# Layer-1 weight loading split by part behind the gathers, index load moved to the sync queue, layer 1 regrouped into two parts and a longer tail, and new engine orders and bank table

A Trainium2 kernel in raw Bass, reviewed for correctness before it was run.

## The reference

~~~python
import numpy as np
import jax
import jax.numpy as jnp
def _softmax(x, axis=-1):
    return jax.nn.softmax(x, axis=axis)
def _gelu(x):
    return jax.nn.gelu(x, approximate=True)
def _silu(x):
    return jax.nn.silu(x)
def _sigmoid(x):
    return jax.nn.sigmoid(x)
def _layernorm(x, axis=-1, eps=1e-05):
    m = jnp.mean(x, axis=axis, keepdims=True)
    v = jnp.var(x, axis=axis, keepdims=True)
    return (x - m) / jnp.sqrt(v + eps)
def _scatter_add(tgt, idx, src, axis=0):
    return tgt.at[idx].add(src)
def _segment_sum(src, seg, n):
    return jax.ops.segment_sum(src, seg, n)
kernel_name = 'mk_dlrm_tower_d1_rec_r8_0eab2f'
def setup_inputs(seed: int=0):
    np.random.seed(seed)
    _w = jnp.asarray
    def _rec_inputs():
        import jax
        import jax.numpy as jnp
        _tk = jax.random.key(seed)
        dense_ctx = jax.random.normal(jax.random.fold_in(_tk, 190), (512, 16), jnp.float32)
        ids = jnp.stack([jax.random.randint(jax.random.fold_in(_tk, 200 + f), (512,), 0, v, jnp.int32) for f, v in enumerate([1250, 1250, 125000, 12500, 12500, 125000, 12500, 12500, 12500, 1000, 1250, 1000, 1000, 1250, 1000, 12500, 125000, 12500, 12500, 1250, 12500, 125000, 1250, 1000, 12500, 125000, 1250, 1000, 1000, 1250, 1250, 125000, 12500, 1000, 1000, 1000, 1250, 1250, 12500, 1250])], axis=1)
        tbl_0 = 0.05 * jax.random.normal(jax.random.fold_in(_tk, 500 + 0), (1250, 32), jnp.float32)
        tbl_1 = 0.05 * jax.random.normal(jax.random.fold_in(_tk, 500 + 1), (1250, 32), jnp.float32)
        tbl_2 = 0.05 * jax.random.normal(jax.random.fold_in(_tk, 500 + 2), (125000, 32), jnp.float32)
        tbl_3 = 0.05 * jax.random.normal(jax.random.fold_in(_tk, 500 + 3), (12500, 32), jnp.float32)
        tbl_4 = 0.05 * jax.random.normal(jax.random.fold_in(_tk, 500 + 4), (12500, 32), jnp.float32)
        tbl_5 = 0.05 * jax.random.normal(jax.random.fold_in(_tk, 500 + 5), (125000, 32), jnp.float32)
        tbl_6 = 0.05 * jax.random.normal(jax.random.fold_in(_tk, 500 + 6), (12500, 32), jnp.float32)
        tbl_7 = 0.05 * jax.random.normal(jax.random.fold_in(_tk, 500 + 7), (12500, 32), jnp.float32)
        tbl_8 = 0.05 * jax.random.normal(jax.random.fold_in(_tk, 500 + 8), (12500, 32), jnp.float32)
        tbl_9 = 0.05 * jax.random.normal(jax.random.fold_in(_tk, 500 + 9), (1000, 32), jnp.float32)
        tbl_10 = 0.05 * jax.random.normal(jax.random.fold_in(_tk, 500 + 10), (1250, 32), jnp.float32)
        tbl_11 = 0.05 * jax.random.normal(jax.random.fold_in(_tk, 500 + 11), (1000, 32), jnp.float32)
        tbl_12 = 0.05 * jax.random.normal(jax.random.fold_in(_tk, 500 + 12), (1000, 32), jnp.float32)
        tbl_13 = 0.05 * jax.random.normal(jax.random.fold_in(_tk, 500 + 13), (1250, 32), jnp.float32)
        tbl_14 = 0.05 * jax.random.normal(jax.random.fold_in(_tk, 500 + 14), (1000, 32), jnp.float32)
        tbl_15 = 0.05 * jax.random.normal(jax.random.fold_in(_tk, 500 + 15), (12500, 32), jnp.float32)
        tbl_16 = 0.05 * jax.random.normal(jax.random.fold_in(_tk, 500 + 16), (125000, 32), jnp.float32)
        tbl_17 = 0.05 * jax.random.normal(jax.random.fold_in(_tk, 500 + 17), (12500, 32), jnp.float32)
        tbl_18 = 0.05 * jax.random.normal(jax.random.fold_in(_tk, 500 + 18), (12500, 32), jnp.float32)
        tbl_19 = 0.05 * jax.random.normal(jax.random.fold_in(_tk, 500 + 19), (1250, 32), jnp.float32)
        tbl_20 = 0.05 * jax.random.normal(jax.random.fold_in(_tk, 500 + 20), (12500, 32), jnp.float32)
        tbl_21 = 0.05 * jax.random.normal(jax.random.fold_in(_tk, 500 + 21), (125000, 32), jnp.float32)
        tbl_22 = 0.05 * jax.random.normal(jax.random.fold_in(_tk, 500 + 22), (1250, 32), jnp.float32)
        tbl_23 = 0.05 * jax.random.normal(jax.random.fold_in(_tk, 500 + 23), (1000, 32), jnp.float32)
        tbl_24 = 0.05 * jax.random.normal(jax.random.fold_in(_tk, 500 + 24), (12500, 32), jnp.float32)
        tbl_25 = 0.05 * jax.random.normal(jax.random.fold_in(_tk, 500 + 25), (125000, 32), jnp.float32)
        tbl_26 = 0.05 * jax.random.normal(jax.random.fold_in(_tk, 500 + 26), (1250, 32), jnp.float32)
        tbl_27 = 0.05 * jax.random.normal(jax.random.fold_in(_tk, 500 + 27), (1000, 32), jnp.float32)
        tbl_28 = 0.05 * jax.random.normal(jax.random.fold_in(_tk, 500 + 28), (1000, 32), jnp.float32)
        tbl_29 = 0.05 * jax.random.normal(jax.random.fold_in(_tk, 500 + 29), (1250, 32), jnp.float32)
        tbl_30 = 0.05 * jax.random.normal(jax.random.fold_in(_tk, 500 + 30), (1250, 32), jnp.float32)
        tbl_31 = 0.05 * jax.random.normal(jax.random.fold_in(_tk, 500 + 31), (125000, 32), jnp.float32)
        tbl_32 = 0.05 * jax.random.normal(jax.random.fold_in(_tk, 500 + 32), (12500, 32), jnp.float32)
        tbl_33 = 0.05 * jax.random.normal(jax.random.fold_in(_tk, 500 + 33), (1000, 32), jnp.float32)
        tbl_34 = 0.05 * jax.random.normal(jax.random.fold_in(_tk, 500 + 34), (1000, 32), jnp.float32)
        tbl_35 = 0.05 * jax.random.normal(jax.random.fold_in(_tk, 500 + 35), (1000, 32), jnp.float32)
        tbl_36 = 0.05 * jax.random.normal(jax.random.fold_in(_tk, 500 + 36), (1250, 32), jnp.float32)
        tbl_37 = 0.05 * jax.random.normal(jax.random.fold_in(_tk, 500 + 37), (1250, 32), jnp.float32)
        tbl_38 = 0.05 * jax.random.normal(jax.random.fold_in(_tk, 500 + 38), (12500, 32), jnp.float32)
        tbl_39 = 0.05 * jax.random.normal(jax.random.fold_in(_tk, 500 + 39), (1250, 32), jnp.float32)
        _rk = jax.random.fold_in(_tk, 7)
        W_top1 = 0.0354441 * jax.random.normal(jax.random.fold_in(_tk, 801), (796, 512), jnp.float32)
        W_top2 = 0.0441942 * jax.random.normal(jax.random.fold_in(_tk, 802), (512, 256), jnp.float32)
        W_top3 = 0.0625 * jax.random.normal(jax.random.fold_in(_tk, 803), (256, 1), jnp.float32)
        b_top1 = jnp.zeros((512,), jnp.float32)
        b_top2 = jnp.zeros((256,), jnp.float32)
        return (dense_ctx, ids, tbl_0, tbl_1, tbl_2, tbl_3, tbl_4, tbl_5, tbl_6, tbl_7, tbl_8, tbl_9, tbl_10, tbl_11, tbl_12, tbl_13, tbl_14, tbl_15, tbl_16, tbl_17, tbl_18, tbl_19, tbl_20, tbl_21, tbl_22, tbl_23, tbl_24, tbl_25, tbl_26, tbl_27, tbl_28, tbl_29, tbl_30, tbl_31, tbl_32, tbl_33, tbl_34, tbl_35, tbl_36, tbl_37, tbl_38, tbl_39, W_top1, b_top1, W_top2, b_top2, W_top3)
    dense_ctx, ids, tbl_0, tbl_1, tbl_2, tbl_3, tbl_4, tbl_5, tbl_6, tbl_7, tbl_8, tbl_9, tbl_10, tbl_11, tbl_12, tbl_13, tbl_14, tbl_15, tbl_16, tbl_17, tbl_18, tbl_19, tbl_20, tbl_21, tbl_22, tbl_23, tbl_24, tbl_25, tbl_26, tbl_27, tbl_28, tbl_29, tbl_30, tbl_31, tbl_32, tbl_33, tbl_34, tbl_35, tbl_36, tbl_37, tbl_38, tbl_39, W_top1, b_top1, W_top2, b_top2, W_top3 = _rec_inputs()
    def _L0_rec_setup():
        import jax, jax.numpy as jnp
        import numpy as np
        NUM_FIELDS = 40
        _I_IDX, _J_IDX = np.triu_indices(NUM_FIELDS, k=1)
        key = jax.random.key(seed)
        k1, k2 = jax.random.split(key)
        batch, num_fields, embed_dim = (1024, NUM_FIELDS, 32)
        num_interactions = num_fields * (num_fields - 1) // 2
        embeddings = jax.random.normal(k1, (batch, num_fields, embed_dim), dtype=jnp.float32)
        W = jax.random.normal(k2, (num_interactions, embed_dim, embed_dim), dtype=jnp.float32)
        return {'embeddings': embeddings, 'W': W}
    _L0_rec_all = _L0_rec_setup()
    _L0_rec_in = {k: v for k, v in _L0_rec_all.items() if k in ('W',)}
    del _L0_rec_all
    return {'dense_ctx': dense_ctx, 'ids': ids, 'tbl_0': tbl_0, 'tbl_1': tbl_1, 'tbl_2': tbl_2, 'tbl_3': tbl_3, 'tbl_4': tbl_4, 'tbl_5': tbl_5, 'tbl_6': tbl_6, 'tbl_7': tbl_7, 'tbl_8': tbl_8, 'tbl_9': tbl_9, 'tbl_10': tbl_10, 'tbl_11': tbl_11, 'tbl_12': tbl_12, 'tbl_13': tbl_13, 'tbl_14': tbl_14, 'tbl_15': tbl_15, 'tbl_16': tbl_16, 'tbl_17': tbl_17, 'tbl_18': tbl_18, 'tbl_19': tbl_19, 'tbl_20': tbl_20, 'tbl_21': tbl_21, 'tbl_22': tbl_22, 'tbl_23': tbl_23, 'tbl_24': tbl_24, 'tbl_25': tbl_25, 'tbl_26': tbl_26, 'tbl_27': tbl_27, 'tbl_28': tbl_28, 'tbl_29': tbl_29, 'tbl_30': tbl_30, 'tbl_31': tbl_31, 'tbl_32': tbl_32, 'tbl_33': tbl_33, 'tbl_34': tbl_34, 'tbl_35': tbl_35, 'tbl_36': tbl_36, 'tbl_37': tbl_37, 'tbl_38': tbl_38, 'tbl_39': tbl_39, 'W_top1': W_top1, 'b_top1': b_top1, 'W_top2': W_top2, 'b_top2': b_top2, 'W_top3': W_top3, 'L0_rec_W': _L0_rec_in['W']}
def reference(dense_ctx, ids, tbl_0, tbl_1, tbl_2, tbl_3, tbl_4, tbl_5, tbl_6, tbl_7, tbl_8, tbl_9, tbl_10, tbl_11, tbl_12, tbl_13, tbl_14, tbl_15, tbl_16, tbl_17, tbl_18, tbl_19, tbl_20, tbl_21, tbl_22, tbl_23, tbl_24, tbl_25, tbl_26, tbl_27, tbl_28, tbl_29, tbl_30, tbl_31, tbl_32, tbl_33, tbl_34, tbl_35, tbl_36, tbl_37, tbl_38, tbl_39, W_top1, b_top1, W_top2, b_top2, W_top3, L0_rec_W):
    import jax
    import jax.numpy as jnp
    def _L0_rec_ref(embeddings, W):
        import jax, jax.numpy as jnp
        import numpy as np
        NUM_FIELDS = 40
        _I_IDX, _J_IDX = np.triu_indices(NUM_FIELDS, k=1)
        vi = embeddings[:, _I_IDX, :]
        vj = embeddings[:, _J_IDX, :]
        return jnp.einsum('bke,kef,bkf->bk', vi, W, vj)
    e = jnp.stack([tbl_0[ids[:, 0]], tbl_1[ids[:, 1]], tbl_2[ids[:, 2]], tbl_3[ids[:, 3]], tbl_4[ids[:, 4]], tbl_5[ids[:, 5]], tbl_6[ids[:, 6]], tbl_7[ids[:, 7]], tbl_8[ids[:, 8]], tbl_9[ids[:, 9]], tbl_10[ids[:, 10]], tbl_11[ids[:, 11]], tbl_12[ids[:, 12]], tbl_13[ids[:, 13]], tbl_14[ids[:, 14]], tbl_15[ids[:, 15]], tbl_16[ids[:, 16]], tbl_17[ids[:, 17]], tbl_18[ids[:, 18]], tbl_19[ids[:, 19]], tbl_20[ids[:, 20]], tbl_21[ids[:, 21]], tbl_22[ids[:, 22]], tbl_23[ids[:, 23]], tbl_24[ids[:, 24]], tbl_25[ids[:, 25]], tbl_26[ids[:, 26]], tbl_27[ids[:, 27]], tbl_28[ids[:, 28]], tbl_29[ids[:, 29]], tbl_30[ids[:, 30]], tbl_31[ids[:, 31]], tbl_32[ids[:, 32]], tbl_33[ids[:, 33]], tbl_34[ids[:, 34]], tbl_35[ids[:, 35]], tbl_36[ids[:, 36]], tbl_37[ids[:, 37]], tbl_38[ids[:, 38]], tbl_39[ids[:, 39]]], axis=1)
    z = _L0_rec_ref(e, L0_rec_W)
    z = z.reshape(z.shape[0], -1)
    h = jnp.concatenate([z, dense_ctx], axis=1)
    h = jnp.maximum(h @ W_top1 + b_top1, 0.0)
    h = jnp.maximum(h @ W_top2 + b_top2, 0.0)
    y = h @ W_top3
    return y
_drawn_inputs = setup_inputs
def setup_inputs(seed=0):
    import zlib
    import numpy as np
    out = dict(_drawn_inputs(seed))
    spreads = {'b_top1': (0.0, 0.1), 'b_top2': (0.0, 0.1)}
    factors = {}
    for name, (base, spread) in spreads.items():
        noise = np.random.default_rng([zlib.crc32(name.encode()), seed]).standard_normal(out[name].shape)
        drawn = base * np.exp(spread * noise) if base else spread * noise
        out[name] = jnp.asarray(drawn.astype(out[name].dtype))
    for name, factor in factors.items():
        out[name] = (out[name] * factor).astype(out[name].dtype)
    return out
~~~

## The kernel before

This version passed the check below.

~~~python
from contextlib import ExitStack
import concourse.bass as bass
import numpy as np
from concourse import mybir
F32 = mybir.dt.float32
BF16 = mybir.dt.bfloat16
F16 = mybir.dt.float16
I32 = mybir.dt.int32
ALU = mybir.AluOpType
ACT = mybir.ActivationFunctionType
P = 128
BATCH = 512
CHUNKS = BATCH // P
FIELDS = 40
DIM = 32
SLOTS = P // DIM
COLUMNS = P // DIM
QUADS = FIELDS // SLOTS
CTX = 16
HID1, HID2 = 512, 256
M1, M2 = HID1 // P, HID2 // P
VOCAB = [1250, 1250, 125000, 12500, 12500, 125000, 12500, 12500, 12500, 1000, 1250, 1000, 1000, 1250, 1000,
         12500, 125000, 12500, 12500, 1250, 12500, 125000, 1250, 1000, 12500, 125000, 1250, 1000, 1000, 1250,
         1250, 125000, 12500, 1000, 1000, 1000, 1250, 1250, 12500, 1250]
HOT_VOCABS = [1000, 1000, 1250, 1250]
HOT_ROWS = P
HOT_AT = [0, 1, 3, 5]
HOTS = SLOTS * len(HOT_AT)
def quads():
    left = list(range(FIELDS))
    hot = []
    for vocab in HOT_VOCABS:
        fields = [f for f in left if VOCAB[f] == vocab][:SLOTS]
        hot.append(fields)
        left = [f for f in left if f not in fields]
    made = [left[i:i + SLOTS] for i in range(0, len(left), SLOTS)]
    return [hot.pop(0) if q in HOT_AT else made.pop(0) for q in range(QUADS)]
QUAD_FIELDS = quads()
GATHERED_AT = [q for q in range(QUADS) if q not in HOT_AT]
HOT_TILES = [-(-v // HOT_ROWS) for v in HOT_VOCABS]
MAX_TILES = max(HOT_TILES)
SPREADS = 2 * len(HOT_AT)
FIRST_ONE_HOT = [sum(HOT_TILES[:h]) for h in range(len(HOT_TILES) + 1)]
PIECES = 3
GROUPS = [(slots, stream) for stream in range(QUADS) for slots in range(stream + 1)]
PAIRS_WITHIN = [(1, 0), (2, 0), (3, 1), (0, 3), (1, 2), (2, 3)]
OPS = [(g, half) for g, (slots, stream) in enumerate(GROUPS) for half in range(1 if slots == stream else 2)]
NOPS = len(OPS)
OPS_OF = [[o for o, (of, _) in enumerate(OPS) if of == g] for g in range(len(GROUPS))]
TILES = 2 * NOPS
LAST = NOPS - 1
GROUP = DIM // SLOTS
ZTILE = SLOTS * GROUP
ZTILES = -(-TILES // ZTILE)
CTX_ROW = 2 * SLOTS
assert NOPS % 2 == 0 and TILES - ZTILE * (ZTILES - 1) == CTX_ROW and CTX_ROW + CTX <= DIM
RING_BANKS = 7
RING_P = 8
RING_ONE_HOT = 6
RING_TABLE = 3
RING_HOT = 2
RING_COPY = 4
PARTS = [(0, 1), (2, 3), (4,)]
TAIL = (5, 6)
TENSOR_ORDER = ("iillllllilllilllllmllmmtlllmlsllslmlllmmssmsmmstslmlllmlslmlllmmlsmssmssmstmsmsmm1mssmssm1mstmmsmssm"
                "1msmsm1mstmsmmssmssm1mssm1mssm1mtmmssmssm1mssmssms1m11msssmm1s")
BANKS = ("0240624304042065202024024024660240240240240206420242064024026403042402460242026406204024020640241422"
         "4642604204246024024604320402462301")
VECTOR_ORDER = ("rooooorooooooooooroowwwwooowworwwwwwwwwwooowwwowowwwwwwwwwwwwwwwwwwwwwwwwwwwwwwwwwwwwwwwwwwwwwwwwwww"
                "wwwawwwwaawwwwwawwwwwwwaawawwwa")
SCALAR_ORDER = ("IIoIIIIILIoLoLooLooLooozLcccLzc1cLcc1zc1c1ccLcczcccccLcccczcccczc")
POOL_OPS = [77, 78, 80, 85, 87, 93, 98]
COPIED_OPS = [28, 32, 34, 37, 45, 47, 48, 54, 56, 60, 62, 64, 67, 69, 73, 75, 81, 84, 89, 92]
SCALAR_ONE_HOTS = [4, 17, 21, 23, 25, 27, 30, 31, 34, 35]
def z_place(t):
    return t // ZTILE, t % SLOTS, t % ZTILE // SLOTS
def in_order(letters, queues):
    order = [queues[letter].pop(0) for letter in letters]
    assert not any(queues.values())
    return order
ALL_COPIED = sorted(POOL_OPS + COPIED_OPS)
HOT_STEPS = [(h, t) for h in range(len(HOT_AT)) for t in range(HOT_TILES[h])]
PE_STEPS = in_order(TENSOR_ORDER, {
    "i": [("spread", h) for h in range(len(HOT_AT))],
    "l": [("hot", step) for step in HOT_STEPS],
    "t": [("turn", q) for q in GATHERED_AT],
    "m": [("map", g) for g in range(len(GROUPS))],
    "s": [("sum", b) for b in range(NOPS // 2 - 1)],
    "1": [("layer1", (part, m)) for part in range(len(PARTS)) for m in range(M1)],
})
LANDINGS = [HOT_AT[what[0]] if kind == "hot" else what for kind, what in PE_STEPS
            if kind == "turn" or kind == "hot" and what[1] == 0]
DVE_STEPS = in_order(VECTOR_ORDER, {
    "r": [("pieces", h) for h in range(len(HOT_AT))],
    "o": [("one_hot", step) for n, step in enumerate(HOT_STEPS) if n not in SCALAR_ONE_HOTS],
    "w": [("weight", o) for o in range(NOPS) if o not in POOL_OPS],
    "a": [("save1", (part, m)) for part in range(1, len(PARTS)) for m in range(M1)],
})
ACT_STEPS = in_order(SCALAR_ORDER, {
    "I": [("ids16", (h, half)) for h in range(len(HOT_AT)) for half in range(2)],
    "o": [("one_hot", HOT_STEPS[n]) for n in SCALAR_ONE_HOTS],
    "L": [("land", q) for q in LANDINGS],
    "c": [("copy", o) for o in ALL_COPIED],
    "z": [("save_z", k) for k in range(ZTILES - 1)],
    "1": [("save1", (0, m)) for m in range(M1)],
})
def bank_users():
    digits = [int(digit) for digit in BANKS]
    banks, before, last = {}, {}, {}
    for step in PE_STEPS + [("tail", m) for m in range(M1)]:
        kind, what = step
        if kind == "sum" or kind == "hot" and what[1]:
            continue
        size = 2 if kind in ("spread", "map") else 1
        uses = 2 if kind == "spread" else len(OPS_OF[what]) if kind == "map" else 1
        banks[step] = [digits.pop(0) for _ in range(uses)]
        own = [(i, bank) for i, low in enumerate(banks[step]) for bank in range(low, low + size)]
        before[step] = list(dict.fromkeys(last[bank] for _, bank in own if bank in last))
        for i, bank in own:
            last[bank] = (step, i)
    assert not digits
    return banks, before
def pair_index(i, j):
    return i * FIELDS - i * (i + 1) // 2 + j - i - 1
def build(nc, ctx_rows, ids, hot_ids, tables, hot_tables, w_pairs, consts, vocab_rows, w1, w2, out):
    with ExitStack() as ctx:
        def sb(name, shape, dt=F32):
            return ctx.enter_context(nc.sbuf_tensor(name, shape, dt))
        def ps(name, shape):
            return ctx.enter_context(nc.psum_tensor(name, shape, F32))
        def sem(name):
            return ctx.enter_context(nc.semaphore(name))
        idx = sb("idx", [P, CHUNKS, FIELDS], I32)
        rows = sb("rows", [P, len(GATHERED_AT), CHUNKS, SLOTS, DIM])
        emb = sb("emb", [P, QUADS, BATCH])
        wall = sb("wall", [P, len(GROUPS), P])
        prod = sb("prod", [P, RING_P, 2, BATCH])
        zt = sb("zt", [P, ZTILES, BATCH])
        ctx_sb = sb("ctx_sb", [P, BATCH])
        vocab = sb("vocab", [P, 4 * MAX_TILES + 1])
        consts_sb = sb("consts_sb", [P, P + GROUP * DIM + M1 + M2 + M2])
        eye_sb = consts_sb[:, :P]
        sel = consts_sb[:, P:P + GROUP * DIM].rearrange("p (m d) -> p m d", d=DIM)
        b1_sb = consts_sb[:, P + GROUP * DIM:P + GROUP * DIM + M1]
        b2_sb = consts_sb[:, P + GROUP * DIM + M1:P + GROUP * DIM + M1 + M2]
        w3_sb = consts_sb[:, P + GROUP * DIM + M1 + M2:]
        y_sb = sb("y_sb", [P, P])
        copied = sb("copied", [P, RING_COPY, 2, BATCH])
        with ExitStack() as early:
            def early_sb(name, shape, dt=F32):
                return early.enter_context(nc.sbuf_tensor(name, shape, dt))
            ids_sb = early_sb("ids_sb", [HOTS, BATCH + HOTS], I32)
            ids_rows = early_sb("ids_rows", [HOTS, BATCH + HOTS], F16)
            ids16 = early_sb("ids16", [P, len(HOT_AT), SLOTS, BATCH], F16)
            one_hot = early_sb("one_hot", [P, RING_ONE_HOT, SLOTS * BATCH], BF16)
            distance = early_sb("distance", [P, SLOTS * BATCH], F16)
            table = early_sb("table", [P, RING_TABLE, SLOTS * MAX_TILES * DIM])
            rest = early_sb("rest", [P, RING_HOT, SLOTS * MAX_TILES * DIM])
            third = early_sb("third", [P, RING_HOT, SLOTS * MAX_TILES * DIM], BF16)
        w1_sb = sb("w1_sb", [P, ZTILES, HID1])
        w2_sb = sb("w2_sb", [P, M1, HID2])
        h1 = sb("h1", [P, M1, BATCH])
        h2 = sb("h2", [P, M2, BATCH])
        ring_ps = ps("ring_ps", [P, RING_BANKS, BATCH])
        z_ps = ps("z_ps", [P, BATCH])
        ids_loaded = sem("ids_loaded")
        vocab_loaded = sem("vocab_loaded")
        const_loaded = sem("const_loaded")
        ctx_loaded = sem("ctx_loaded")
        mlp_loaded = sem("mlp_loaded")
        wload = [sem(f"wload{q}") for q in range(QUADS)]
        gathered = [sem(f"gathered{k}") for k in range(len(GATHERED_AT))]
        hot_ids_loaded = sem("hot_ids_loaded")
        ids_rows_done = sem("ids_rows_done")
        spread_done = sem("spread_done")
        table_loaded = [sem(f"table_loaded{h}") for h in range(len(HOT_AT))]
        ids16_done = sem("ids16_done")
        rest_done = sem("rest_done")
        third_done = sem("third_done")
        distance_done = sem("distance_done")
        one_hot_by_vector = sem("one_hot_by_vector")
        one_hot_by_scalar = sem("one_hot_by_scalar")
        one_hot_used = sem("one_hot_used")
        turned = sem("turned")
        landed = sem("landed")
        mapped = sem("mapped")
        weighted = sem("weighted")
        copied_ready = sem("copied_ready")
        weighted_pool = sem("weighted_pool")
        summed = sem("summed")
        z_saved = sem("z_saved")
        last_z_saved = sem("last_z_saved")
        lin_done = sem("lin_done")
        lin_saved = sem("lin_saved")
        last_added = sem("last_added")
        h1_ready = sem("h1_ready")
        h2_done = sem("h2_done")
        h2_ready = sem("h2_ready")
        y_done = sem("y_done")
        y_saved = sem("y_saved")
        stored = sem("stored")
        banks, before = bank_users()
        def bank(step):
            low, = banks[step]
            return ring_ps[:, low, :]
        def pair(step, i):
            return ring_ps[:, banks[step][i]:banks[step][i] + 2, :]
        def op_banks(o):
            g, half = OPS[o]
            return pair(("map", g), half)
        others = [i for i in range(RING_BANKS) if i not in [banks["tail", m][0] for m in range(M1)]]
        h2_ps = [ring_ps[:, others[m], :] for m in range(M2)]
        y_ps = ring_ps[:, others[M2], :P]
        def landings(q):
            return LANDINGS.index(q) + 1
        def by_pool(o):
            return sum(p <= o for p in POOL_OPS)
        def by_vector(o):
            return o + 1 - by_pool(o)
        def copies(o):
            return sum(c <= o for c in ALL_COPIED)
        def copied_op(o):
            return copied[:, ALL_COPIED.index(o) % RING_COPY]
        def multiply(eng, o, products):
            slots, _ = GROUPS[OPS[o][0]]
            return eng.tensor_tensor(prod[:, o % RING_P], products,
                                     emb[:, slots:slots + 1, :].to_broadcast([P, 2, BATCH]), ALU.mult)
        def width(h):
            return SLOTS * HOT_TILES[h] * DIM
        def first_piece(h):
            halves = table[:, h % RING_TABLE, :width(h)].bitcast(BF16)
            return halves.rearrange("v (n two) -> v n two", two=2)[:, :, 1]
        def second_piece(h):
            halves = rest[:, h % RING_HOT, :width(h)].bitcast(BF16)
            return halves.rearrange("v (n two) -> v n two", two=2)[:, :, 1]
        def vocab_column(h, t, sign=1):
            kind = 0 if HOT_VOCABS[h] == HOT_VOCABS[0] else 1
            first = (kind if sign > 0 else 2 + kind) * MAX_TILES + t
            return vocab[:, first:first + 1]
        block = ctx.enter_context(nc.Block())
        @block.sync
        def _(sp):
            def load_table(h):
                if h >= RING_TABLE:
                    sp.wait_ge(one_hot_used, FIRST_ONE_HOT[h - RING_TABLE + 1])
                sp.dma_start(table[:, h % RING_TABLE, :width(h)], hot_tables[h]).then_inc(table_loaded[h], 16)
            def load_weights(q):
                first = GROUPS.index((0, q))
                sp.dma_start(wall[:, first:first + q + 1, :].rearrange("p g n -> p (g n)"),
                             w_pairs[:, first * P:(first + q + 1) * P]).then_inc(wload[q], 16)
            load_table(0)
            sp.dma_start(vocab[:], vocab_rows).then_inc(vocab_loaded, 16)
            load_table(1)
            load_weights(0)
            load_weights(1)
            sp.dma_start(consts_sb[:], consts).then_inc(const_loaded, 16)
            load_weights(2)
            load_table(2)
            for q in range(3, QUADS):
                load_weights(q)
            for h in range(RING_TABLE, len(HOT_AT)):
                load_table(h)
            sp.dma_start(ctx_sb[:], ctx_rows).then_inc(ctx_loaded, 16)
            sp.wait_ge(one_hot_used, FIRST_ONE_HOT[-1])
            sp.dma_start(w1_sb[:], w1.rearrange("k p n -> p k n")).then_inc(mlp_loaded, 16)
            sp.dma_start(w2_sb[:], w2.rearrange("(k p) n -> p k n", p=P)).then_inc(mlp_loaded, 16)
            sp.wait_ge(y_saved, 1)
            sp.dma_start(out.rearrange("(c b) o -> c (b o)", b=P), y_sb[::DIM, :]).then_inc(stored, 16)
            sp.wait_ge(stored, 16)
        @block.gpsimd
        def _(pool):
            pool.wait_ge(ids_loaded, 16)
            for k, q in enumerate(GATHERED_AT):
                for r, f in enumerate(QUAD_FIELDS[q]):
                    for c in range(CHUNKS):
                        nc.gpsimd.indirect_dma_start(
                            rows[:, k, c, r, :], None, tables[f], bass.IndirectOffsetOnAxis(ap=idx[:, c, f:f + 1], axis=0)
                        ).then_inc(gathered[k], 16)
            for o in POOL_OPS:
                pool.wait_ge(copied_ready, copies(o))
                pool.wait_ge(summed, (o - RING_P) // 2 + 1)
                multiply(nc.gpsimd, o, copied_op(o)).then_inc(weighted_pool, 1)
        @block.scalar
        def _(act):
            def ids_to_16(h, half):
                act.wait_ge(spread_done, 2 * h + half + 1)
                nc.scalar.activation(ids16[:, h, 2 * half:2 * half + 2, :], pair(("spread", h), half),
                                     ACT.Copy).then_inc(ids16_done, 1)
            def make_one_hot(h, t):
                n = FIRST_ONE_HOT[h] + t
                act.wait_ge(vocab_loaded, 16)
                act.wait_ge(ids16_done, 2 * h + 2)
                if n >= RING_ONE_HOT:
                    act.wait_ge(one_hot_used, n - RING_ONE_HOT + 1)
                if SCALAR_ONE_HOTS.index(n):
                    act.wait_ge(one_hot_by_scalar, SCALAR_ONE_HOTS.index(n))
                nc.scalar.activation(distance[:], ids16[:, h].rearrange("p r b -> p (r b)"), ACT.Abs,
                                     bias=vocab_column(h, t, -1)).then_inc(distance_done, 1)
                act.wait_ge(distance_done, SCALAR_ONE_HOTS.index(n) + 1)
                nc.scalar.activation(one_hot[:, n % RING_ONE_HOT, :], distance[:], ACT.Relu, bias=vocab[:, 4 * MAX_TILES:],
                                     scale=-1.0).then_inc(one_hot_by_scalar, 1)
            def land(q):
                if q in HOT_AT:
                    h = HOT_AT.index(q)
                    act.wait_ge(one_hot_used, FIRST_ONE_HOT[h + 1])
                    nc.scalar.activation(emb[:, q, :], bank(("hot", (h, 0))), ACT.Copy).then_inc(landed, 1)
                else:
                    act.wait_ge(turned, GATHERED_AT.index(q) + 1)
                    nc.scalar.activation(emb[:, q, :], bank(("turn", q)), ACT.Copy).then_inc(landed, 1)
            def copy_op(o):
                i = ALL_COPIED.index(o)
                if i >= RING_COPY:
                    freed = ALL_COPIED[i - RING_COPY]
                    if freed in POOL_OPS:
                        act.wait_ge(weighted_pool, by_pool(freed))
                    else:
                        act.wait_ge(weighted, by_vector(freed))
                act.wait_ge(mapped, o + 1)
                nc.scalar.activation(copied_op(o), op_banks(o), ACT.Copy).then_inc(copied_ready, 1)
            def save_z(k):
                act.wait_ge(summed, GROUP * (k + 1))
                nc.scalar.activation(zt[:, k, :], z_ps[:], ACT.Copy).then_inc(z_saved, 1)
            def layer1(m):
                if m == 0:
                    act.wait_ge(const_loaded, 16)
                act.wait_ge(lin_done, m + 1)
                nc.scalar.activation(h1[:, m, :], bank(("layer1", (0, m))), ACT.Identity,
                                     bias=b1_sb[:, m:m + 1]).then_inc(lin_saved, 1)
            act.dma_start(ids_sb[:], hot_ids).then_inc(hot_ids_loaded, 16)
            act.dma_start(idx[:].rearrange("p c f -> p (c f)"), ids).then_inc(ids_loaded, 16)
            act.wait_ge(hot_ids_loaded, 16)
            nc.scalar.activation(ids_rows[:], ids_sb[:], ACT.Copy).then_inc(ids_rows_done, 1)
            for kind, what in ACT_STEPS:
                if kind == "ids16":
                    ids_to_16(*what)
                elif kind == "one_hot":
                    make_one_hot(*what)
                elif kind == "land":
                    land(what)
                elif kind == "copy":
                    copy_op(what)
                elif kind == "save_z":
                    save_z(what)
                else:
                    layer1(what[1])
            for m in range(M1):
                act.wait_ge(last_added, m + 1)
                nc.scalar.activation(h1[:, m, :], h1[:, m, :], ACT.Relu).then_inc(h1_ready, 1)
            for m in range(M2):
                act.wait_ge(h2_done, m + 1)
                nc.scalar.activation(h2[:, m, :], h2_ps[m], ACT.Relu, bias=b2_sb[:, m:m + 1]).then_inc(h2_ready, 1)
        @block.vector
        def _(dve):
            def rest_of_first(h):
                dve.wait_ge(table_loaded[h], 16)
                if h >= RING_HOT:
                    dve.wait_ge(one_hot_used, FIRST_ONE_HOT[h - RING_HOT + 1])
                nc.vector.tensor_tensor(rest[:, h % RING_HOT, :width(h)], table[:, h % RING_TABLE, :width(h)],
                                        first_piece(h), ALU.subtract).then_inc(rest_done, 1)
            def third_piece(h):
                dve.wait_ge(rest_done, h + 1)
                nc.vector.tensor_tensor(third[:, h % RING_HOT, :width(h)], rest[:, h % RING_HOT, :width(h)],
                                        second_piece(h), ALU.subtract).then_inc(third_done, 1)
            def make_one_hot(h, t):
                n = FIRST_ONE_HOT[h] + t
                dve.wait_ge(vocab_loaded, 16)
                dve.wait_ge(ids16_done, 2 * h + 2)
                if n >= RING_ONE_HOT:
                    dve.wait_ge(one_hot_used, n - RING_ONE_HOT + 1)
                nc.vector.tensor_scalar(one_hot[:, n % RING_ONE_HOT, :], ids16[:, h].rearrange("p r b -> p (r b)"),
                                        vocab_column(h, t), None, ALU.is_equal).then_inc(one_hot_by_vector, 1)
            def weight_op(o):
                slots, _ = GROUPS[OPS[o][0]]
                dve.wait_ge(landed, landings(slots))
                if o >= RING_P:
                    dve.wait_ge(summed, (o - RING_P) // 2 + 1)
                if o in COPIED_OPS:
                    dve.wait_ge(copied_ready, copies(o))
                    multiply(nc.vector, o, copied_op(o)).then_inc(weighted, 1)
                else:
                    dve.wait_ge(mapped, o + 1)
                    multiply(nc.vector, o, op_banks(o)).then_inc(weighted, 1)
            def layer1(part, m):
                dve.wait_ge(lin_done, M1 * part + m + 1)
                if m == 0:
                    dve.wait_ge(lin_saved, M1 * part)
                nc.vector.tensor_tensor(h1[:, m, :], bank(("layer1", (part, m))), h1[:, m, :], ALU.add).then_inc(lin_saved, 1)
            for kind, what in DVE_STEPS:
                if kind == "pieces":
                    rest_of_first(what)
                    third_piece(what)
                elif kind == "one_hot":
                    make_one_hot(*what)
                elif kind == "weight":
                    weight_op(what)
                else:
                    layer1(*what)
            dve.wait_ge(ctx_loaded, 16)
            dve.wait_ge(summed, NOPS // 2)
            nc.vector.tensor_tensor(zt[:, ZTILES - 1, :], z_ps[:], ctx_sb[:], ALU.add).then_inc(last_z_saved, 1)
            for m in range(M1):
                dve.wait_ge(lin_done, len(PARTS) * M1 + m + 1)
                if m == 0:
                    dve.wait_ge(lin_saved, len(PARTS) * M1)
                nc.vector.tensor_tensor(h1[:, m, :], bank(("tail", m)), h1[:, m, :], ALU.add).then_inc(last_added, 1)
            dve.wait_ge(y_done, 1)
            nc.vector.tensor_copy(y_sb[:], y_ps).then_inc(y_saved, 1)
        @block.tensor
        def _(pe):
            def banks_free(step):
                for (kind, what), i in before[step]:
                    if kind == "spread":
                        pe.wait_ge(ids16_done, 2 * what + i + 1)
                    elif kind == "hot":
                        pe.wait_ge(landed, landings(HOT_AT[what[0]]))
                    elif kind == "turn":
                        pe.wait_ge(landed, landings(what))
                    elif kind == "layer1":
                        pe.wait_ge(lin_saved, M1 * what[0] + what[1] + 1)
                    elif OPS_OF[what][i] in ALL_COPIED:
                        pe.wait_ge(copied_ready, copies(OPS_OF[what][i]))
                    else:
                        pe.wait_ge(weighted, by_vector(OPS_OF[what][i]))
            def spread(h):
                if h == 0:
                    pe.wait_ge(ids_rows_done, 1)
                banks_free(("spread", h))
                for r in range(SLOTS):
                    f = SLOTS * h + r
                    column = ids_rows[:, BATCH + f:BATCH + f + 1].to_broadcast([HOTS, HOT_ROWS])
                    mm = nc.tensor.matmul(pair(("spread", h), r // 2)[:, r % 2, :], column, ids_rows[:, :BATCH],
                                          start=True, stop=True)
                    if r % 2:
                        mm.then_inc(spread_done, 1)
            def look_up(h, t):
                n = FIRST_ONE_HOT[h] + t
                if t == 0:
                    banks_free(("hot", (h, 0)))
                    pe.wait_ge(third_done, h + 1)
                if n in SCALAR_ONE_HOTS:
                    pe.wait_ge(one_hot_by_scalar, SCALAR_ONE_HOTS.index(n) + 1)
                else:
                    pe.wait_ge(one_hot_by_vector, n + 1 - sum(a < n for a in SCALAR_ONE_HOTS))
                for k, piece in enumerate([first_piece(h), second_piece(h), third[:, h % RING_HOT, :width(h)]]):
                    shaped = piece.rearrange("v (r t d) -> v r t d", r=SLOTS, d=DIM)
                    for r in range(SLOTS):
                        mm = nc.tensor.matmul(bank(("hot", (h, 0)))[DIM * r:DIM * (r + 1), :], shaped[:, r, t, :],
                                              one_hot[:, n % RING_ONE_HOT, r * BATCH:(r + 1) * BATCH],
                                              start=t == 0 and k == 0, stop=t == HOT_TILES[h] - 1 and k == PIECES - 1)
                mm.then_inc(one_hot_used, 1)
            def turn(q):
                k = GATHERED_AT.index(q)
                if k == 0:
                    pe.wait_ge(const_loaded, 16)
                banks_free(("turn", q))
                pe.wait_ge(gathered[k], 16 * SLOTS * CHUNKS)
                for c in range(CHUNKS):
                    mm = nc.tensor.transpose(bank(("turn", q))[:, c * P:(c + 1) * P],
                                             rows[:, k, c].rearrange("b r d -> b (r d)"), eye_sb)
                mm.then_inc(turned, 1)
            def map_group(g):
                slots, stream = GROUPS[g]
                if slots == 0:
                    pe.wait_ge(wload[stream], 16)
                    pe.wait_ge(landed, landings(stream))
                banks_free(("map", g))
                height = P // 2 if slots == stream else DIM
                for i in range(P // height):
                    own = slice(height * i, height * (i + 1))
                    for c in range(2):
                        half = slice(P // 2 * c, P // 2 * (c + 1))
                        mm = nc.tensor.matmul(pair(("map", g), i // 2)[half, i % 2, :], wall[own, g, half],
                                              emb[own, stream, :], start=True, stop=True)
                    if i % 2:
                        mm.then_inc(mapped, 1)
            def sum_ops(b):
                if b == 0:
                    pe.wait_ge(const_loaded, 16)
                pe.wait_ge(weighted, by_vector(2 * b + 1))
                if by_pool(2 * b + 1) > by_pool(2 * b - 1):
                    pe.wait_ge(weighted_pool, by_pool(2 * b + 1))
                for t in range(SLOTS * b, SLOTS * (b + 1)):
                    k, g, m = z_place(t)
                    if t % ZTILE == 0 and k:
                        pe.wait_ge(z_saved, k)
                    last = m == GROUP - 1 or t >= TILES - SLOTS
                    mm = nc.tensor.matmul(z_ps[DIM * g:DIM * (g + 1), :], sel[:, m, :],
                                          prod[:, t // 2 % RING_P, t % 2, :],
                                          start=m == 0, stop=last)
                mm.then_inc(summed, 1)
            def layer1(bank, ks, m, start=True, stop=True):
                for k in ks:
                    for c in range(COLUMNS):
                        first = m * P + DIM * c
                        mm = nc.tensor.matmul(bank[DIM * c:DIM * (c + 1), :], w1_sb[:, k, first:first + DIM], zt[:, k, :],
                                              start=start and k == ks[0], stop=stop and k == ks[-1])
                return mm
            for kind, what in PE_STEPS:
                if kind == "spread":
                    spread(what)
                elif kind == "hot":
                    look_up(*what)
                elif kind == "turn":
                    turn(what)
                elif kind == "map":
                    map_group(what)
                elif kind == "sum":
                    sum_ops(what)
                else:
                    part, m = what
                    pe.wait_ge(z_saved, PARTS[part][-1] + 1)
                    pe.wait_ge(mlp_loaded, 32)
                    banks_free(("layer1", what))
                    layer1(bank(("layer1", what)), PARTS[part], m).then_inc(lin_done, 1)
            pe.wait_ge(z_saved, TAIL[0] + 1)
            for m in range(M1):
                banks_free(("tail", m))
                layer1(bank(("tail", m)), TAIL[:1], m, stop=False)
                if m == 0:
                    sum_ops(LAST // 2)
            pe.wait_ge(lin_saved, len(PARTS) * M1)
            pe.wait_ge(last_z_saved, 1)
            for m in range(M1):
                layer1(bank(("tail", m)), TAIL[1:], m, start=False).then_inc(lin_done, 1)
            for m in range(M2):
                for k in range(M1):
                    if m == 0:
                        pe.wait_ge(h1_ready, k + 1)
                    for c in range(COLUMNS):
                        first = m * P + DIM * c
                        mm = nc.tensor.matmul(h2_ps[m][DIM * c:DIM * (c + 1), :], w2_sb[:, k, first:first + DIM],
                                              h1[:, k, :], start=k == 0, stop=k == M1 - 1)
                mm.then_inc(h2_done, 1)
            for k in range(M2):
                pe.wait_ge(h2_ready, k + 1)
                for c in range(CHUNKS):
                    mm = nc.tensor.matmul(y_ps[DIM * c:DIM * (c + 1), :], w3_sb[:, k:k + 1].to_broadcast([P, DIM]),
                                          h2[:, k, c * P:(c + 1) * P], start=k == 0, stop=k == M2 - 1)
            mm.then_inc(y_done, 1)
def packed_weights(w):
    def block(slot_field, stream_field):
        if slot_field < stream_field:
            return w[pair_index(slot_field, stream_field)].T
        return w[pair_index(stream_field, slot_field)]
    packed = np.zeros((SLOTS, DIM, len(GROUPS), SLOTS, DIM), w.dtype)
    for g, (slots, stream) in enumerate(GROUPS):
        of = PAIRS_WITHIN if slots == stream else [(s, r) for s in range(SLOTS) for r in range(SLOTS)]
        for s, r in of:
            packed[r, :, g, s] = block(QUAD_FIELDS[slots][s], QUAD_FIELDS[stream][r])
    return packed.reshape(P, len(GROUPS) * P)
def packed_layer1(w):
    packed = np.zeros((ZTILES, P, w.shape[1]), w.dtype)
    for o, (g, half) in enumerate(OPS):
        slots, stream = GROUPS[g]
        for i in range(2):
            k, col, m = z_place(2 * o + i)
            if slots == stream:
                pairs = PAIRS_WITHIN[3 * i:3 * (i + 1)]
            else:
                pairs = [(s, 2 * half + i) for s in range(SLOTS)]
            for s, r in pairs:
                a, b = sorted((QUAD_FIELDS[slots][s], QUAD_FIELDS[stream][r]))
                packed[k, DIM * col + SLOTS * m + s] = w[pair_index(a, b)]
    packed[ZTILES - 1, CTX_ROW:CTX_ROW + CTX] = w[FIELDS * (FIELDS - 1) // 2:]
    return packed
def table_rows(table, tiles):
    rows = np.zeros((HOT_ROWS * tiles, DIM), table.dtype)
    rows[:len(table)] = table
    return rows.reshape(HOT_ROWS, tiles * DIM)
def kernel(**inputs):
    import concourse.bacc as bacc
    from concourse.bass_utils import run_bass_kernel_spmd
    ctx_rows = np.zeros((P, BATCH), np.float32)
    ctx_rows[CTX_ROW:CTX_ROW + CTX] = np.asarray(inputs["dense_ctx"]).T
    selectors = np.zeros((P, GROUP, DIM), np.float32)
    for p in range(P):
        selectors[p, np.arange(GROUP), SLOTS * np.arange(GROUP) + p // DIM] = 1
    ids = np.asarray(inputs["ids"])
    hot = [QUAD_FIELDS[q] for q in HOT_AT]
    arrays = {
        "ctx_rows": ctx_rows,
        "ids": np.ascontiguousarray(ids.reshape(CHUNKS, P, FIELDS).transpose(1, 0, 2)).reshape(P, CHUNKS * FIELDS),
        "hot_ids": np.concatenate([np.stack([ids[:, f] for fields in hot for f in fields]), np.eye(HOTS, dtype=ids.dtype)],
                                  axis=1),
        **{f"table{f}": np.asarray(inputs[f"tbl_{f}"]) for q in GATHERED_AT for f in QUAD_FIELDS[q]},
        **{f"hot_table{h}": np.concatenate([table_rows(np.asarray(inputs[f"tbl_{f}"]), HOT_TILES[h]) for f in fields], axis=1)
           for h, fields in enumerate(hot)},
        "w_pairs": packed_weights(np.asarray(inputs["L0_rec_W"])),
        "vocab_rows": np.concatenate(
            [sign * (tiles * np.arange(P)[:, None] + np.arange(MAX_TILES))
             for sign in (1, -1) for tiles in (HOT_TILES[0], HOT_TILES[-1])] + [np.ones((P, 1))], axis=1).astype(np.float32),
        "consts": np.concatenate([
            np.eye(P, dtype=np.float32), selectors.reshape(P, GROUP * DIM),
            np.asarray(inputs["b_top1"]).reshape(M1, P).T, np.asarray(inputs["b_top2"]).reshape(M2, P).T,
            np.asarray(inputs["W_top3"]).reshape(M2, P).T], axis=1),
        "w1": packed_layer1(np.asarray(inputs["W_top1"])),
        "w2": np.asarray(inputs["W_top2"]),
    }
    nc = bacc.Bacc("TRN2", target_bir_lowering=False, num_devices=1)
    aps = {name: nc.dram_tensor(name, a.shape, mybir.dt.from_np(a.dtype), kind="ExternalInput").ap()
           for name, a in arrays.items()}
    out = nc.dram_tensor("y", (BATCH, 1), F32, kind="ExternalOutput").ap()
    tables = {f: aps.pop(f"table{f}") for q in GATHERED_AT for f in QUAD_FIELDS[q]}
    hot_tables = [aps.pop(f"hot_table{h}") for h in range(len(HOT_AT))]
    build(nc, tables=tables, hot_tables=hot_tables, out=out, **aps)
    results = run_bass_kernel_spmd(nc, [arrays], core_ids=[0])
    return results.results[0]["y"]
~~~

## The change

The change gets the gather indices on chip first, from the sync queue, and holds the layer-1 weights back behind the third gather so that they do not compete with the gathers. The weights then arrive in three loads, each with its own semaphore, so each layer-1 part waits only for its own slice. Layer 1 runs as two parts plus a tail over z tiles 4, 5 and 6. The static orders of all engines, the PSUM bank table and the split of work between vector, scalar and Pool are regenerated to suit.

~~~diff
--- before.py
+++ after.py
@@ -59,20 +59,21 @@
 RING_ONE_HOT = 6
 RING_TABLE = 3
 RING_HOT = 2
 RING_COPY = 4
-PARTS = [(0, 1), (2, 3), (4,)]
-TAIL = (5, 6)
-TENSOR_ORDER = ("iillllllilllilllllmllmmtlllmlsllslmlllmmssmsmmstslmlllmlslmlllmmlsmssmssmstmsmsmm1mssmssm1mstmmsmssm"
-                "1msmsm1mstmsmmssmssm1mssm1mssm1mtmmssmssm1mssmssms1m11msssmm1s")
-BANKS = ("0240624304042065202024024024660240240240240206420242064024026403042402460242026406204024020640241422"
-         "4642604204246024024604320402462301")
-VECTOR_ORDER = ("rooooorooooooooooroowwwwooowworwwwwwwwwwooowwwowowwwwwwwwwwwwwwwwwwwwwwwwwwwwwwwwwwwwwwwwwwwwwwwwwww"
-                "wwwawwwwaawwwwwawwwwwwwaawawwwa")
-SCALAR_ORDER = ("IIoIIIIILIoLoLooLooLooozLcccLzc1cLcc1zc1c1ccLcczcccccLcccczcccczc")
-POOL_OPS = [77, 78, 80, 85, 87, 93, 98]
-COPIED_OPS = [28, 32, 34, 37, 45, 47, 48, 54, 56, 60, 62, 64, 67, 69, 73, 75, 81, 84, 89, 92]
-SCALAR_ONE_HOTS = [4, 17, 21, 23, 25, 27, 30, 31, 34, 35]
+W1_BEHIND = 2
+PARTS = [(0, 1), (2, 3)]
+TAIL = (4, 5, 6)
+TENSOR_ORDER = ("iiilllllilllllllllllmmmtslmlllmllmllllsmssmssmmtslmllsmlllmlllmmlsmssmstmsmssmmsm1mssmssm1mtsmsmmssm"
+                "1mssm1mssmtsmmsmssm1m1m1msmstmssmsmmsmsmsmsm1mssmssmssmsms")
+BANKS = ("0240246025024066240240240240662402402402402642024020462402406246024204260420642046204024062460462040"
+         "624024204204204062402402406452")
+VECTOR_ORDER = ("roooooooroooooooorwoowwwoowowowwwrwwwwowwwowowowowwwwwwwwwwwwwwwwwwwwwwwwwwwwwwwwwwwwwwwwwwwwwwwwaww"
+                "awwwwawwwwwwwwwwawwwwwwww")
+SCALAR_ORDER = ("IIIIIIoILIoLoLooLooLooozLcLcczc11cLz11cLzcccccccLcccccczcccccccccz")
+POOL_OPS = [73, 75, 76, 79, 85, 88, 93, 96, 98]
+COPIED_OPS = [28, 30, 34, 37, 47, 62, 69, 70, 74, 80, 81, 82, 83, 84, 89, 90, 91, 92, 95]
+SCALAR_ONE_HOTS = [6, 16, 20, 22, 25, 27, 29, 30, 34, 35]
 def z_place(t):
     return t // ZTILE, t % SLOTS, t % ZTILE // SLOTS
 def in_order(letters, queues):
     order = [queues[letter].pop(0) for letter in letters]
@@ -166,9 +167,10 @@
         ids_loaded = sem("ids_loaded")
         vocab_loaded = sem("vocab_loaded")
         const_loaded = sem("const_loaded")
         ctx_loaded = sem("ctx_loaded")
-        mlp_loaded = sem("mlp_loaded")
+        w1_loaded = [sem(f"w1_loaded{part}") for part in range(len(PARTS) + 1)]
+        w2_loaded = sem("w2_loaded")
         wload = [sem(f"wload{q}") for q in range(QUADS)]
         gathered = [sem(f"gathered{k}") for k in range(len(GATHERED_AT))]
         hot_ids_loaded = sem("hot_ids_loaded")
         ids_rows_done = sem("ids_rows_done")
@@ -247,8 +249,9 @@
             def load_weights(q):
                 first = GROUPS.index((0, q))
                 sp.dma_start(wall[:, first:first + q + 1, :].rearrange("p g n -> p (g n)"),
                              w_pairs[:, first * P:(first + q + 1) * P]).then_inc(wload[q], 16)
+            sp.dma_start(idx[:].rearrange("p c f -> p (c f)"), ids).then_inc(ids_loaded, 16)
             load_table(0)
             sp.dma_start(vocab[:], vocab_rows).then_inc(vocab_loaded, 16)
             load_table(1)
             load_weights(0)
@@ -261,10 +264,13 @@
             for h in range(RING_TABLE, len(HOT_AT)):
                 load_table(h)
             sp.dma_start(ctx_sb[:], ctx_rows).then_inc(ctx_loaded, 16)
             sp.wait_ge(one_hot_used, FIRST_ONE_HOT[-1])
-            sp.dma_start(w1_sb[:], w1.rearrange("k p n -> p k n")).then_inc(mlp_loaded, 16)
-            sp.dma_start(w2_sb[:], w2.rearrange("(k p) n -> p k n", p=P)).then_inc(mlp_loaded, 16)
+            sp.wait_ge(gathered[W1_BEHIND], 16 * SLOTS * CHUNKS)
+            for part, ks in enumerate([*PARTS, TAIL]):
+                own = slice(ks[0], ks[-1] + 1)
+                sp.dma_start(w1_sb[:, own, :], w1[own].rearrange("k p n -> p k n")).then_inc(w1_loaded[part], 16)
+            sp.dma_start(w2_sb[:], w2.rearrange("(k p) n -> p k n", p=P)).then_inc(w2_loaded, 16)
             sp.wait_ge(y_saved, 1)
             sp.dma_start(out.rearrange("(c b) o -> c (b o)", b=P), y_sb[::DIM, :]).then_inc(stored, 16)
             sp.wait_ge(stored, 16)
         @block.gpsimd
@@ -326,9 +332,8 @@
                 act.wait_ge(lin_done, m + 1)
                 nc.scalar.activation(h1[:, m, :], bank(("layer1", (0, m))), ACT.Identity,
                                      bias=b1_sb[:, m:m + 1]).then_inc(lin_saved, 1)
             act.dma_start(ids_sb[:], hot_ids).then_inc(hot_ids_loaded, 16)
-            act.dma_start(idx[:].rearrange("p c f -> p (c f)"), ids).then_inc(ids_loaded, 16)
             act.wait_ge(hot_ids_loaded, 16)
             nc.scalar.activation(ids_rows[:], ids_sb[:], ACT.Copy).then_inc(ids_rows_done, 1)
             for kind, what in ACT_STEPS:
                 if kind == "ids16":
@@ -508,25 +513,28 @@
                     sum_ops(what)
                 else:
                     part, m = what
                     pe.wait_ge(z_saved, PARTS[part][-1] + 1)
-                    pe.wait_ge(mlp_loaded, 32)
+                    pe.wait_ge(w1_loaded[part], 16)
                     banks_free(("layer1", what))
                     layer1(bank(("layer1", what)), PARTS[part], m).then_inc(lin_done, 1)
-            pe.wait_ge(z_saved, TAIL[0] + 1)
+            pe.wait_ge(z_saved, TAIL[-2] + 1)
+            pe.wait_ge(w1_loaded[len(PARTS)], 16)
             for m in range(M1):
                 banks_free(("tail", m))
-                layer1(bank(("tail", m)), TAIL[:1], m, stop=False)
+                layer1(bank(("tail", m)), TAIL[:-1], m, stop=False)
                 if m == 0:
                     sum_ops(LAST // 2)
             pe.wait_ge(lin_saved, len(PARTS) * M1)
             pe.wait_ge(last_z_saved, 1)
             for m in range(M1):
-                layer1(bank(("tail", m)), TAIL[1:], m, start=False).then_inc(lin_done, 1)
+                layer1(bank(("tail", m)), TAIL[-1:], m, start=False).then_inc(lin_done, 1)
             for m in range(M2):
                 for k in range(M1):
                     if m == 0:
                         pe.wait_ge(h1_ready, k + 1)
+                    if m == 0 and k == 0:
+                        pe.wait_ge(w2_loaded, 16)
                     for c in range(COLUMNS):
                         first = m * P + DIM * c
                         mm = nc.tensor.matmul(h2_ps[m][DIM * c:DIM * (c + 1), :], w2_sb[:, k, first:first + DIM],
                                               h1[:, k, :], start=k == 0, stop=k == M1 - 1)
~~~

## The check

The check is the build for the chip, then a run in the instruction-level simulator with its race detector on. The run must end, and the outputs must be finite and agree with the reference within bounds. The ways it can end:

A. it passes
B. a data race: two accesses to the same memory (SBUF, PSUM or DRAM) that nothing orders, a PSUM bank conflict among them
C. a semaphore race: a wait that different increments can meet, or an increment or clear that is not ordered with a wait and can change what the wait sees
D. deadlock or hang: instructions wait on each other for ever, whether the build finds the cycle, the simulator stops, or the run times out
E. NaN or inf turns up in an output or on the way
F. wrong values: finite, but they differ from the reference by more than the check allows
G. a read of memory that was never written or still holds another tile's data, or an access out of bounds
H. the build refuses the kernel: no space, an operand or instruction that the hardware rules do not allow, or a check of the builder such as low-precision accumulation
I. the chip stops the program with an error

## The review, before the run

**Order strings (build asserts).** With 36 one-hot steps, 55 groups and 100 ops, the tensor order needs 4 i, 36 l, 6 t, 55 m, 49 s and 8 `1`, 158 in all; counted, it matches. The vector order needs 4 r, 26 o, 91 w, 4 a. The scalar order needs 8 I, 10 o, 10 L, 28 c, 6 z, 4 `1`. `POOL_OPS` (9) and `COPIED_OPS` (19) are disjoint. `BANKS` needs 8+4+6+100+8+4 = 130 digits and has 130. Dealt out step by step, digit 6 falls only on one-bank uses (hot, turn, layer1, tail), so no pair runs past bank 6.

**PSUM reuse.** `hot` 1 sits in bank 5. Its earlier user is the second half of spread 2 (`ids16_done` 6). Its next user is op 2 on (4,5), which waits for `landed` 2.
- The tail banks are 6, 4, 5, 2. Bank 6 waits `lin_saved` 8, banks 4 and 5 wait `copied_ready` 28 (op 98), and bank 2 waits `weighted` 90 (op 97).
- `others` becomes [0, 1, 3] for h2 and y. Those writes follow `h1_ready`, hence `last_added`, hence every vector weight (op 99 on bank 0 included) and every scalar copy.

**Deadlock, the least trusted place.** The regenerated orders were walked against each other.
- Early: i3 stands after l4, and ACT's one-hot 6 before it needs only `one_hot_used` 1. l16 reuses bank 6 after turn 2 and needs `landed` 3. ACT reaches that after one-hots 16 and 20, which need at most 15 uses when 16 are done.
- Layer 1 part 0: the first `1` follows s15, and save_z(1) needs `summed` 16. Part 1 starts after s31, and save_z(3) needs 32.
- Bank 6 chain: 1(1,1) needs `lin_saved` 5, from the vector add after op 66. 1(1,2) needs 6, after op 68. Turn 9 needs 7, after op 72, which needs `summed` 33, and s32 precedes it. The last add follows op 87, which g50 needs; 1(1,3) is issued before g50.
- Copy ring: c79 frees slot 73 (Pool 1), c83 frees 79 (Pool 4, needing `summed` 36), c91 frees 85, c92 frees 88. All are met by earlier sums.
- End: s48 needs z_saved 6. ACT does c98 first (`mapped` 99 from g53, before s48), then save_z(5) with `summed` 48 from s47. s49 needs op 99 and Pool's ninth, both satisfiable.

No cycle found.

**Overlaid memory.** `w1_sb`, `w2_sb`, `h1` and `h2` lie over the early buffers. The loads still stand behind `sp.wait_ge(one_hot_used, FIRST_ONE_HOT[-1])`, and that matmul follows the one-hots, pieces and spread. `h1` is first written after `lin_done`, itself behind `w1_loaded[0]`.

**New load semaphores.** Each `w1_loaded[part]` gets one DMA of 16 and one threshold of 16. The slices 0:2, 2:4 and 4:7 are disjoint and cover 7. PE waits on each before use, including `w1_loaded[len(PARTS)]` before the tail. `w2_loaded` is waited on before the first h2 matmul. No `mlp_loaded` remains. `gathered[2]` is waited on at its full total, 256, and Pool issues all gathers before any multiply, so SP cannot block it.

**Index load.** `idx` moves to SP. Its only reader, Pool, still waits `ids_loaded` 16.

**lin_saved with two writers.** ACT gives 1 to 4. The vector engine adds only after `dve.wait_ge(lin_saved, M1 * part)` = 4, so no lower wait can be met by the wrong engine. The tail waits 8 before it reads `h1` again.

**lin_done.** 8 from the parts plus 4 from the tail; the vector tail waits 9 to 12.

**Values.** The tail starts its group at k=4 and finishes at k=6 with `start=False`, with nothing in those banks between. Tiles 0–1, 2–3 and 4–6 cover all seven, and bias is added once. `pe.wait_ge(z_saved, TAIL[-2] + 1)` = 6 covers tiles 4 and 5; tile 6 waits `last_z_saved`. Summation order changes only at fp32 level.

**Product ring.** Every block waits on both `weighted` and, when it holds a Pool op, `weighted_pool`. Blocks 36 to 39, 42, 44, 46, 48 and 49 were checked.

Chances: A 93, B 2, C 1, D 2, E 0.3, F 0.7, G 0.3, H 0.6, I 0.1.

Forecast: A

## The result

The version passed the check. It also gave the right result on a Trainium2 chip.

## Which parts matter

Each of these was run through the same check:

- the change without its part at lines 524 to 529 (from `layer1(bank(("tail", m)), TAIL[1:], m, start=False).then_inc(lin_done,`) of the kernel before: failed with a data race ("RaceCondition: Single-core race (core 0) / READ(w2_sb) without proper synchronization with prior op WRITE(w2_sb) that updates w2_loaded to 16, but this READ only waited on w2_loaded >= 0. The prior op is SDMA packets on HWDGE queue of SP (qSPDynamicHW) engines 0,1,2,3,4,5,6,7,8,9,10,11,12,13,14,15 (#21 on engine 0). / Prior Instruction I-76 :  SP DMACopy out=[dt.float32@w2_sb_set:[[1024, 128], [256, 4], [1, 256]]] in=[dt.float32@w2_set:[[256, 128], [32768, 4], [1, 256]]] queue=qSPDynamicHW mode=Copy oob_is_err=True cce_op=AluOpType.bypass single_packet=F")

## Why

**The w2 load, settled by a run.** Before the change, one wait covered both weight arrays: `pe.wait_ge(mlp_loaded, 32)`, ahead of the first layer-1 matmul. The change splits that semaphore, so the waits on `w1_loaded` no longer say anything about `w2_sb`. The new line `pe.wait_ge(w2_loaded, 16)`, under `if m == 0 and k == 0`, stands before the first matmul that reads `w2_sb`. Every later read is issued after it in PE order.

The run without this part failed with a data race: `READ(w2_sb) without proper synchronization`, where the read `only waited on w2_loaded >= 0`. That the load is issued long before its use does not count as order.

The same left-out part holds the change from `TAIL[1:]` to `TAIL[-1:]`. With `TAIL = (4, 5, 6)`, `TAIL[:-1]` adds tiles 4 and 5. The old slice would then add tiles 5 and 6, so tile 5 would count twice. The race was reported instead, so the effect on the values alone is not run.

**The w1 loads.** Each of the three DMAs has its own semaphore, worth 16, and each wait asks for 16. The slices 0:2, 2:4 and 4:7 cover the seven z tiles that the two parts and the tail read. One shared semaphore with thresholds 16, 32 and 48 would have been the easy slip. The Trainium skill's page "DMA: Bandwidth & Descriptors" says a later DMA's early engine completions can fill the count of an earlier one. That variant is not run.

**Memory used again.** `w1_sb`, `w2_sb`, `h1` and `h2` are allocated after the `early` stack has closed, so they may take the space of the one-hot and table buffers. The kept line `sp.wait_ge(one_hot_used, FIRST_ONE_HOT[-1])` asks for 36, the last look-up. That matmul follows every one-hot and every table piece. The added wait on `gathered[W1_BEHIND]` is no substitute, because the gathers do not read those buffers. Dropping the older wait is not run.

**The sync queue.** SP now waits on `gathered[2]` for 16·4·4 = 256, the full total. Pool issues those gathers after `pool.wait_ge(ids_loaded, 16)`, and the index load is SP's first DMA, ahead of that wait. Had the load stood behind the wait in SP's code, SP would wait for Pool's gathers and Pool for SP's load. That order is not run.

**The tail.** Its group opens at tile 4 with `stop=False` and closes at tile 6 with `start=False`. Between the two come only matmuls into the other tail banks and `sum_ops(LAST // 2)`, which writes `z_ps`. Tiles 4 and 5 stand behind `pe.wait_ge(z_saved, TAIL[-2] + 1)`, which is 6. Block 48 opens z tile 6 and already waits for `z_saved` 6 earlier in the PE stream, so this line restates an order that exists. Tile 6 waits for `last_z_saved`.

**Counts that moved with PARTS.** `lin_saved` now ends at 8: ACT gives 1 to 4, and the vector engine adds only after it has seen 4. `lin_done` reaches 8 from the parts and 12 from the tail. Both waits are written with `len(PARTS)`, so they follow the new grouping.

**What is not settled.** The pass shows that the regenerated orders and bank table hold together, but no run isolates one of them. Whether the third gather is the best point to hold the weights back is a matter of timing, and no time is shown.

## On a chip

A simulator pass leaves open how the DMA and engine timings fall on silicon, though the check's race detector does look for PSUM bank conflicts. Here the version also gave the right result on a Trainium2 chip, which rests on the reported result; how many runs that was is not shown.

## The review in hindsight

The forecast of A was right. The step that a run bears out was tracing the split of `mlp_loaded` into its readers: "`w2_loaded` is waited on before the first h2 matmul." The run without that part failed with a race on exactly that buffer.

The review also checked that "Tiles 0–1, 2–3 and 4–6 cover all seven", and it put tiles 4 and 5 behind one wait and tile 6 behind another. Coverage alone would not exclude the double count that the old tail slice would have made; the split into 4 and 5, then 6, does.

It gave least trust to the regenerated orders and walked them with numbers, from the first `1` after s15 to the bank 6 chain and the copy ring. The pass agrees with "No cycle found." No run shown tests one of those chains alone, so they rest on the counting and on the pass as a whole.

## What to carry to other kernels

When one load semaphore is split, list every buffer the old wait covered and find a new wait before the first read of each, on each engine that reads it. The run here failed with a race on the one buffer whose new wait was left out. Give each DMA in flight its own semaphore and wait for its full count, or wait on a shared one for the total of all its DMAs, as the gathers here do, because a partial count can be met by another DMA's completions. When the boundary between groups of an accumulation moves, check both slices together, so that each index is added exactly once.
